# Two post-norm transformer layers, the first with routed and shared experts

A Trainium2 kernel in raw Bass, and a series of changes to it. Each change is traced through the code, then its result is given.

The kernel runs two post-norm transformer layers over four batches of 512 tokens: rotary attention followed by a shared expert and routed experts, then attention with biases followed by a ReLU MLP. Each engine has its own program; the tensor, scalar and vector engines walk the same step lists `a_steps` and `c_steps`, the sync and gpsimd programs only `c_steps`, each acting only on the steps that concern it. Most tensor-engine products pass through three rotating PSUM banks, 5 to 7: `take` waits on `unit_free`, `filled` waits on `unit_full`, and the engine that empties the bank increments `unit_free`. First-layer scores use banks 0 to 3 and attention outputs bank 4, each with semaphores of its own. DMAs on the sync engine load operands and pass parts through DRAM, and further semaphores such as `parts_ready`, `rope_done` and `s_ones` order the engines' accesses to SBUF.

## The inputs

The reference program's inputs, by name, type and shape:

~~~text
L0_attn_x: float32 [4, 512, 256]
L0_attn_q_kernel: float32 [256, 256]
L0_attn_k_kernel: float32 [256, 64]
L0_attn_v_kernel: float32 [256, 64]
L0_attn_out_kernel: float32 [256, 256]
L0_ffn_router_w: float32 [8, 256]
L0_ffn_gate_up_proj: float32 [8, 256, 1024]
L0_ffn_down_proj: float32 [8, 512, 256]
L0_ffn_shared_gate_w: float32 [256, 512]
L0_ffn_shared_up_w: float32 [256, 512]
L0_ffn_shared_down_w: float32 [512, 256]
L1_attn_W_qkv: float32 [768, 256]
L1_attn_b_qkv: float32 [768]
L1_attn_W_out: float32 [256, 256]
L1_attn_b_out: float32 [256]
L1_ffn_w_up_q: int32 [1024, 256]
L1_ffn_w_up_scale: float32 [1024, 4]
L1_ffn_b_up: float32 [1024]
L1_ffn_w_up_lora_a: float32 [256, 16]
L1_ffn_w_up_lora_b: float32 [16, 1024]
L1_ffn_w_down_q: int32 [256, 1024]
L1_ffn_w_down_scale: float32 [256, 16]
L1_ffn_b_down: float32 [256]
L1_ffn_w_down_lora_a: float32 [1024, 16]
L1_ffn_w_down_lora_b: float32 [16, 256]
~~~

## The kernel

This version passes the check below. Parts that the changes do not touch are left out, as marked.

~~~python
from contextlib import ExitStack
import numpy as np
import concourse.bass as bass
from concourse import mybir
F32 = mybir.dt.float32
BF16 = mybir.dt.bfloat16
I32 = mybir.dt.int32
U32 = mybir.dt.uint32
ALU = mybir.AluOpType
ACT = mybir.ActivationFunctionType
AX = mybir.AxisListType
P = 128
B = 4
S = 512
C = 256
NC_ = C // P
NT = S // P
TT = B * NT
NH = 16
HD = C // NH
KV0 = 4
QK0 = C + KV0 * HD
QKV0 = C + 2 * KV0 * HD
E = 8
FE = 512
NF = FE // P
MT = TT + E - 1
HID = 1024
NK = HID // P
RANK = 16
BLOCK = 64
HG = NH // 4
STACK = 6 * HD
UNITS = 3
WIDE = 4
OPENING = ("max", 0)
LN_EPS = 1e-5
RMS_EPS = 1e-6
NEG = -1e30
MAXES = [(qt, h, 4 // (qt + 1) if qt < 2 else 1) for half in range(2) for qt in range(NT)
         for h in range(NH // 2 * half, NH // 2 * (half + 1), 4 // (qt + 1) if qt < 2 else 1)]
A_START = """X0 X1 Q0 Q1 Q2 Q3 rp0 rp1 +X0 +X1 V0 T0 rp2 T1 T2 +Q0 +Q1 +Q2 +Q3 +rp0 +rp1 +rp2"""
A_FIRST = """.rw0 | | | | | +T0 .F0 | >X0 | +T1 | +T2 | .F1 | >X1 | | | .F2 | | |"""
A_SECOND = """-F3 .V0 +Q0 | -P0 | -P1 +Q1 | +Q2 | +Q3 | .F0 +rp0 +rp1 +rp2 | -N0 -N1 | -R0 -Sg0 | -Sg1
-Sg2 -Sg3 | +T0 -Su0 .F1 | +T1 +T2 | -Su1 -Su2 | -Su3 | .F2 | -D0 | -D1 |"""
A_THIRD = """-F3 .V0 +X0 +X1 | +Q0 -P0 | -P1 | +Q1 | +Q2 | .F0 +Q3 +rp0 +rp1 +rp2 | -N0 -N1 | | -Sg0
-Sg1 -R0 -Sg2 -Sg3 | -Su0 .F1 | +T0 | +T1 +T2 -Su1 | -Su2 | -Su3 .F2 | -D0 | -D1 |"""
A_LAST = """.V0 -F3 | | -P0 | -P1 | | .F0 | -N0 | -N1 | -R0 | .F1 | | | | .F2 | | |"""
A_END = """-F3 =Sg0 =Sg1 -P0 -P1 =Sg2 =Sg3 =Su0 -N0 -N1 =Su1 -R0 =Su2 RK0 =Su3 rs0 =D0 -Sg0 =D1 ID0 re0 -Sg1 -Su0 -Su1"""
C_START = """Wb0 Wat0 Wat1 Wat2 *Sg2 *Sg3 *Su2 *Su3 Wq0 Wq1 Wq2 Wo0 cL0 cL1 cE0 *D0 *D1 cX0 cX1 +cL0 +cL1 cQ0 cQ1 cK0 cQ2
cK1 cQ3 cK2 cV0 cK3 cV1 +cE0 Wu0 Wu1 Wu2 Wu3 +cX0 +cX1 +cQ0 +cK0 m m m m +cQ1 +cK1 m m m m m m +cQ2 +cK2 m m m m m m
+cQ3 +cK3 m m m m m m m m m m m m m m m m m m Wd0 m m Wd1 m m Wd2 m m Wd3 m m m m cm0 +cV0 cM0 +cV1"""
C_FIRST = """Wul0 Wdl0 +m +m | Wul1 Wdl1 +m +m +m | Wul2 Wdl2 +m +m +m | Wul3 Wdl3 +m +m +m | .cF0 +m +m | +m +m +m +m | +m +m +m +m
| +m +m +m +m | .cF1 +m +m | +m +m +m +m | +m +m +m +m | +m +m +m +m +m | .cF2 +m +m +m +m | +cm0 +cM0 | >cL0 | >cL1 >cE0 |"""
C_SECOND = """-cF3 +cX0 | -cP0 +cX1 +cQ0 | +cK0 -cP1 +cQ1 | +cK1 +cQ2 | .cF0 +cQ3 +cK2 =cO0 +cK3 | +cV0 +cV1 =cO1
# ... lines 56 to 58 left out
C_THIRD = """-cF3 +cX0 | -cP0 +cX1 +cQ0 | +cK0 -cP1 +cQ1 | +cK1 +cQ2 | .cF0 +cQ3 +cK2 =cO0 +cK3 | +cV0 +cV1 =cO1
# ... lines 60 to 62 left out
C_LAST = """-cF3 | -cP0 | -cP1 | =cO0 | .cF0 =cO1 -cN0 -cN1 | -cH0 -cH1 | -cH2 | -cH3 | .cF1 -cH4 | -cH5 |  |
-cH6 | .cF2 -cH7 | -cD0 | -cD1 | -cO0 |"""
C_END = """-cF3 =cD2 -cP0 -cP1 =cD3 -cN0 -cI0 -cI1 -cI2 -cI3 -cI4 -cN1 -cI5 -cI6 -cI7 =cO1 -cI8 -cI9
-cI10 -cI11 -cD0 -cI12 -cI13 -cD1 -cI14 -cI15 -cO0 -cD2 -cD3 -cO1"""
DVE_ONLY = ("rp", "rs", "re", "V", "F", "cF", "cK", "cL", "cE", "cm", "cO")
# ... lines 68 to 98 left out
def a_order():
    return (expand(A_START, 0, [0]) + attention_order([A_FIRST, A_SECOND, A_THIRD, A_LAST], "att")
            + expand(A_END, B, [0]))
def c_order():
    return (expand(C_START, 0, [0]) + attention_order([C_FIRST, C_SECOND, C_THIRD, C_LAST], "catt")
            + expand(C_END, B, [0]))
def post_ln_layers(nc, ins, out):
# ... lines 106 to 108 left out
    with ExitStack() as ctx:
        words = (nc.sbuf_bytes_remaining() if callable(nc.sbuf_bytes_remaining) else nc.sbuf_bytes_remaining) // 32 * 8 - 8
        arena = ctx.enter_context(nc.sbuf_tensor("arena", [P, words], F32))
        ps = ctx.enter_context(nc.psum_tensor("ps", [P, 8, 512], F32))
        top = [0]
        def place(shape, dt=F32):
            n = int(np.prod(shape)) * (2 if dt == BF16 else 4)
            n = (n + 31) // 32 * 8
            at = top[0]
            top[0] += n
            assert top[0] <= words, (top[0] * 4, words * 4)
            ap = arena[:, at:at + n]
            if dt != F32:
                ap = ap.bitcast(dt)
            ap = ap[:, 0:int(np.prod(shape))]
            if len(shape) > 1:
                names = "abcd"[:len(shape)]
                ap = ap.rearrange(f"p ({' '.join(names)}) -> p {' '.join(names)}",
                                  **{x: s for x, s in zip(names[1:], shape[1:])})
            return ap
# ... lines 129 to 252 left out
        ck_stack = place([2, NH, S], BF16)
        k_one_rows = arena[STACK:STACK + 2, k_one_at:top[0]]
        assert top[0] <= dn_at
        top[0] = dn_at
        cv_aug = place([2, NT, NH, 2 * HD])
        hid_t = place([NK, S])
        assert top[0] <= after_dn
        top[0] = zone
        bv_b = place([C])
        bo_b = place([C])
        bd_b = place([C])
        yrow = place([NT, C])
        c_x_t = place([NC_, S])
        c_a_t = place([NC_, S])
        c_x3_t = place([NC_, S])
        y2 = place([NT, C])
        mneg = place([NT, NH])
        mparts = place([NT, 2, NH], BF16)
        m_t = place([S], BF16)
        cattn = place([S])
        cresid = place([S])
        cresid_first = c_x3_t[:, 0, :]
        assert top[0] <= zone_end, (top[0], zone_end)
        top[0] = raw_at
        cparts = place([2, 3, S], BF16)
        qf = [place([S])]
        cprobs = place([2, 4, S])
        co_sb = place([HG, S])
        assert top[0] <= raw_end
# ... lines 282 to 285 left out
        qscr = nc.dram_tensor("q_stacks_dram", [B, 2, 6, P, S], BF16).ap()
        kscr = nc.dram_tensor("k_stack_dram", [B, 6, KV0 * HD, S], BF16).ap()
        cscr = nc.dram_tensor("stacks_dram", [B, 2, 2, 6, P, S], BF16).ap()
        xs_dram = nc.dram_tensor("xs_dram", [TT * P, C], F32).ap()
        yg_dram = nc.dram_tensor("yg_dram", [MT * P, C], F32).ap()
        def sem(name):
            return ctx.enter_context(nc.semaphore(name))
        s_ident = sem("identity_loaded")
        s_const = sem("rope_tables_and_triangle_loaded")
        s_small = sem("small_operands_loaded")
        s_x = [sem(f"x_loaded{b}") for b in range(B)]
        s_w0 = sem("attn_weights_loaded")
        s_w1 = sem("shared_weights_loaded")
        s_gu = sem("gate_up_loaded")
        s_dn = sem("down_loaded")
        s_xs = sem("xs_in_dram")
        hot_ready = sem("one_hots_ready")
        s_ones = sem("ones_ready")
        unit_full = [sem(f"unit_full{i}") for i in range(UNITS)]
        unit_free = [sem(f"unit_free{i}") for i in range(UNITS)]
        rope_done = sem("rope_done")
        v_ready = sem("v_ready")
        part1 = sem("part1_ready")
        parts_ready = sem("parts_ready")
        s_scr = [sem(f"parts_in_dram{i}") for i in range(2)]
        s_stack = [sem(f"stacks_loaded{i}") for i in range(2)]
        s_stack2 = [sem(f"last_q_stacks_loaded{i}") for i in range(2)]
        s_full = [sem(f"scores_full{i}") for i in range(2)]
        exp_done = [sem(f"exp_done{i}") for i in range(2)]
        masked = sem("probs_masked")
        pv_done = sem("pv_done")
        o_evac = sem("o_evacuated")
        at_ready = sem("attention_rows_ready")
# ... lines 319 to 363 left out
        def yrow_of(b):
            return c_a_t.rearrange("p c (h n) -> p (c h) n", n=C) if b == 1 else yrow
        def h_of(b, f):
            if b < B - 1:
                return h_t[:, f, :]
            return h_last[:, f, :] if f < NF // 2 else hid_t[:, f - NF // 2, :]
        def qk_columns(i):
            return slice(C, QK0) if i == 0 else slice(P * (i - 1), P * i)
        def qk_width(i):
            return KV0 * HD if i == 0 else P
        def bank(step):
            return ps[:, 8 - UNITS + unit_no[step] % UNITS, :]
        def take(pe, step):
            if step[:2] == OPENING:
                if step[2] >= WIDE:
                    pe.wait_ge(max_free[step[2] % WIDE], step[2] // WIDE)
                return ps[:, step[2] % WIDE, :]
            u = unit_no[step]
            if u >= UNITS:
                pe.wait_ge(unit_free[u % UNITS], u // UNITS)
            return ps[:, 8 - UNITS + u % UNITS, :]
        def filled(eng, step):
            if step[:2] == OPENING:
                eng.wait_ge(max_full[step[2] % WIDE], step[2] // WIDE + 1)
                return ps[:, step[2] % WIDE, :]
            u = unit_no[step]
            eng.wait_ge(unit_full[u % UNITS], u // UNITS + 1)
            return ps[:, 8 - UNITS + u % UNITS, :]
        def consumed(eng, step):
            if step[:2] == OPENING:
                eng.wait_ge(max_free[step[2] % WIDE], step[2] // WIDE + 1)
                return
            u = unit_no[step]
            eng.wait_ge(unit_free[u % UNITS], u // UNITS + 1)
        def full_of(step):
            if step[:2] == OPENING:
                return max_full[step[2] % WIDE]
            return unit_full[unit_no[step] % UNITS]
        def free_of(step):
            if step[:2] == OPENING:
                return max_free[step[2] % WIDE]
            return unit_free[unit_no[step] % UNITS]
        block = ctx.enter_context(nc.Block())
        head0, headc = NT * HG, NT * HG
        @block.sync
        def _(sp):
            x_rows = ins["x"].rearrange("b (t p) c -> b p t c", p=P)
            sp.dma_start(ident, ins["ident"]).then_inc(s_ident, 16)
            sp.dma_start(x_sb[:, 0:NT, :], x_rows[0]).then_inc(s_x[0], 16)
            sp.dma_start(w_qkv[:, :, 0:C], ins["q_kernel"].rearrange("(c p) n -> p c n", p=P)).then_inc(s_w0, 16)
            sp.dma_start(w_qkv[:, :, C:QK0], ins["k_kernel"].rearrange("(c p) n -> p c n", p=P)).then_inc(s_w0, 16)
            sp.dma_start(w_qkv[:, :, QK0:QKV0], ins["v_kernel"].rearrange("(c p) n -> p c n", p=P)).then_inc(s_w0, 16)
            for dst, name in ((cosb, "cos"), (sinb, "sin"), (upper, "upper")):
                sp.dma_start(dst, ins[name]).then_inc(s_const, 16)
            for dst, src in ((w_o, ins["out_kernel"].rearrange("(c p) n -> p c n", p=P)), (tok_id, ins["tok_id"]),
                             (n_rw[0:E], ins["router_w"]), (iotae, ins["iotae"]), (iotaj, ins["iotaj"]),
# ... lines 420 to 426 left out
            def layer0_parts(b, i):
                w = qk_width(i)
                for j in range(3):
                    if i == 0:
                        dst, src = kscr[b], parts[0:w, 0, 0:3 - j, :]
                    else:
                        dst, src = qscr[b, i - 1], parts[0:w, i % 2, j:j + 1, :].to_broadcast([w, 3 - j, S])
                    sp.dma_start(dst[(0, 3, 5)[j]:(3, 5, 6)[j]].rearrange("r p n -> p r n"), src).then_inc(s_scr[i % 2], 16)
# ... lines 435 to 452 left out
            def gate_up_load(experts):
                for e in experts:
                    sp.dma_start(gu[:, e, :, :], ins["gate_up_proj"][e].rearrange("(c p) n -> p c n", p=P))\
                      .then_inc(s_gu, 16)
            def xs_store(b):
                sp.wait_ge(xs_ready, b + 1)
                sp.dma_start(xs_dram[S * b:S * (b + 1), :].rearrange("(t p) c -> p t c", p=P), xs).then_inc(s_xs, 16)
# ... lines 460 to 492 left out
            def y_store(j, half):
                sp.wait_ge(y_sb, j + 1)
                sp.dma_start(yg_dram[bass.ds(j * P, P), :], yg[:, half, :]).then_inc(y_st[half], 16)
# ... lines 496 to 502 left out
            for dst, src in ((bv_b, ins["b_qkv"][2 * C:3 * C]), (bo_b, ins["b_out"]), (bd_b, ins["b_down"])):
                sp.dma_start(dst, src.rearrange("(a n) -> a n", a=1).to_broadcast([P, C])).then_inc(s_bias, 16)
            sp.dma_start(k_one_rows, ins["bf16_ones"]).then_inc(kones, 16)
            for step in c_steps:
# ... lines 507 to 537 left out
        def _(pe):
            def transposes(step, pieces):
                dst = take(pe, step)
                for col, src, idn, rows in pieces:
                    n = src.shape[0]
                    last = nc.tensor.transpose(dst[0:rows, col:col + n], src, idn)
                last.then_inc(full_of(step), 1)
            def products(step, groups):
                dst = take(pe, step)
                for (rows, lo, hi), pairs in groups:
                    for n, (a, w) in enumerate(pairs):
                        last = nc.tensor.matmul(dst[0:rows, lo:hi], a, w, start=(n == 0), stop=(n == len(pairs) - 1))
                last.then_inc(full_of(step), 1)
            def cols(t):
                return slice(P * t, P * (t + 1))
            def shared_expert(step):
                n, b, i = step
                if n == "D":
                    for f in range(NF):
                        consumed(pe, ("Su", b, f))
                    products(step, [((P, C * t, C * (t + 1)), [(h_of(b, f)[:, cols(2 * i + t)], s_down[:, f, :])
                                                              for f in range(NF)]) for t in range(2)])
                else:
                    pe.wait_ge(s_w1, 48)
                    w = s_gate if n == "Sg" else s_up
                    products(step, [((P, 0, S), [(w[:, c, cols(i)], x1_of[b][:, c, :]) for c in range(2)])])
            def xg_turn(j, half, n, i):
                pe.wait_ge(xg_in[half], 16 * (i + 1))
                if n:
                    pe.wait_ge(xgt_sb, j)
                for c in range(2):
                    last = nc.tensor.transpose(ps[:, 4, cols(c)], xg[:, half, cols(c)], ident)
                last.then_inc(xgt_ps, 1)
            pe.wait_ge(s_ident, 16)
            for step in a_steps:
                n, b, i = step
                if n == "rw":
                    pe.wait_ge(s_small, 96)
                    transposes(step, [(E * c, n_rw[0:E, cols(c)], ident[0:E, 0:E], P) for c in range(2)])
                elif n == "X":
                    pe.wait_ge(s_x[b], 16)
                    transposes(step, [(P * (2 * t + c), x_sb[:, NT * b + 2 * i + t, cols(c)], ident, P)
                                for t in range(2) for c in range(2)])
                elif n == "Q":
                    consumed(pe, ("X", b, 0))
                    consumed(pe, ("X", b, 1))
                    pe.wait_ge(s_w0, 48)
                    products(step, [((P, 0, QKV0), [(x_t[:, c, cols(i)], w_qkv[:, c, :]) for c in range(2)])])
                elif n == "T":
                    pe.wait_ge(rope_done, 3 * b + i + 1)
                    transposes(step, [(P * t, rot[:, t, qk_columns(i)], ident, qk_width(i)) for t in range(NT)])
                elif n == "attS":
                    hg, kt = i // NT, i % NT
                    if i == 0:
# ... lines 592 to 631 left out
                elif n == "RK":
                    consumed(pe, ("R", B - 1, 0))
                    pe.wait_ge(topped, 2 * B)
                    pe.wait_ge(s_const, 48)
                    pe.wait_ge(s_ones, 2)
                    flat = onehot.rearrange("p t e -> p (t e)")
                    products(step, [((P, 0, P), [(upper, flat)]), ((P, P, 2 * P), [(ones, flat)])])
# ... lines 639 to 646 left out
            def gate_or_up(j, half, n, up, e):
                if not up:
                    pe.wait_ge(xgt_sb, j + 1)
                    if n >= 2:
                        pe.wait_ge(h_done, j - 1)
                for c in range(2):
                    last = nc.tensor.matmul(ps[:, 2 * half + up, :], xg_t[:, half, c, :],
                                            gu[:, e, c, FE * up:FE * (up + 1)], start=(c == 0), stop=(c == 1))
                last.then_inc(u_full if up else g_full, 1)
            def h_turn(j, half, n):
                pe.wait_ge(h_done, j + 1)
                if n:
                    pe.wait_ge(ht_sb, j)
                for f in range(NF):
                    last = nc.tensor.transpose(ps[:, 5, cols(f)], hh[:, half, cols(f)], ident)
                last.then_inc(ht_ps, 1)
            def down(j, half, n, e):
                pe.wait_ge(ht_sb, j + 1)
                if n >= 2:
                    pe.wait_ge(y_sb, j - 1)
                for f in range(NF):
                    last = nc.tensor.matmul(ps[:, 6 + half, 0:C], hh_t[:, half, f, :], dn[:, e, f, :],
                                            start=(f == 0), stop=(f == NF - 1))
                last.then_inc(y_full, 1)
            def expert(j):
                return pe.value_load(ej_i[0:1, bass.ds(j, 1)], min_val=0, max_val=E - 1)
# ... lines 673 to 679 left out
            def tile_body(j, half, n, i, last=0):
                if last < 2:
                    e1 = expert(j + 1)
                    gate_or_up(j + 1, 1 - half, n + 1, 0, e1)
                h_turn(j, half, n)
                if last < 1:
                    xg_turn(j + 2, half, n + 2, i)
                if last < 2:
                    gate_or_up(j + 1, 1 - half, n + 1, 1, e1)
                down(j, half, n, expert(j))
# ... lines 690 to 699 left out
            for step in c_steps:
# ... lines 701 to 801 left out
                elif n == "cI":
                    half, k = i // NK, i % NK
                    consumed(pe, ("cN", b, half))
                    tok = slice(C * half, C * half + C)
                    products(step, [((P, 0, C), [(w_up[:, c, cols(k)], c_x3_t[:, c, tok]) for c in range(2)])])
                elif n == "cD":
                    for k in range(NK):
                        consumed(pe, ("cI", b, NK * (i // 2) + k) if ("cI", b, 0) in unit_no else ("cH", b, k))
                    products(step, [((P, 0, C), [(hid_t[:, k, cols(i)], w_dn[:, k, :]) for k in range(NK)])])
        @block.scalar
        def _(act):
            copy = ACT.Copy
            for step in a_steps:
                n, b, i = step
                if n == "Q":
                    if i == 0 and b:
                        act.wait_ge(parts_ready, 3 * b)
                        act.wait_ge(v_ready, b)
                    src = filled(act, step)
                    nc.scalar.activation(rot[:, i, 0:C], src[:, 0:C], ACT.Square, accum_out=ss[:, 0, i:i + 1])
                    nc.scalar.activation(rot[:, i, C:QK0], src[:, C:QK0], ACT.Square, accum_out=ss[:, 1, i:i + 1])
                    nc.scalar.activation(qkv[:, i, :], src[:, 0:QKV0], copy).then_inc(free_of(step), 1)
                elif n == "T":
                    if 3 * b + i >= 2:
                        act.wait_ge(s_scr[i % 2], 96 * b if i == 0 else 48 * b if i == 1 else 96 * b + 48)
                    src = filled(act, step)
                    w = qk_width(i)
                    nc.scalar.activation(parts[0:w, i % 2, 0, :], src[0:w, :], copy).then_inc(part1, 1)
                elif n == "attS":
                    if head0 * b + i >= 2:
                        act.wait_ge(pv_done, head0 * b + i - 1)
                    probs = (probs0, probs1)[i % 2]
                    for p in range(2):
                        act.wait_ge(s_full[p], head0 * b + i + 1)
                        nc.scalar.activation(probs[:, 2 * p:2 * p + 2, :], ps[:, 2 * p:2 * p + 2, :], ACT.Exp)\
                          .then_inc(exp_done[p], 1)
                elif n == "attP" and i % NT == NT - 1:
                    act.wait_ge(pv_done, head0 * b + i + 1)
                    if b and i == NT - 1:
                        act.wait_ge(at_ready, 2 * b)
                    nc.scalar.activation(o_sb[:, i // NT, :], ps[:, 4, :], copy).then_inc(o_evac, 1)
                elif n in ("X", "N"):
                    dst = {"X": x_t, "N": x1_of[b]}[n]
                    src = filled(act, step).rearrange("p (t c n) -> p t c n", t=2, c=2)
                    nc.scalar.activation(dst[:, :, 2 * P * i:2 * P * (i + 1)].rearrange("p c (t n) -> p t c n", t=2),
                                         src, copy).then_inc(free_of(step), 1)
                elif n == "R":
                    act.wait_ge(topped, 2 * b + 1)
                    nc.scalar.activation(score_e, top8[:, :, 0], ACT.Exp, scale=-1.0).then_inc(exp_sc, 1)
                elif n == "Sg":
                    src = filled(act, step)
                    if 0 < b < B - 1 and i == 0:
                        filled(act, ("D", b - 1, 0))
                        filled(act, ("D", b - 1, 1))
                    nc.scalar.activation(h_of(b, i), src, ACT.Silu).then_inc(free_of(step), 1)
            def silu_tile(j, half, n):
                act.wait_ge(g_full, j + 1)
                if n >= 2:
                    act.wait_ge(h_done, j - 1)
                nc.scalar.activation(sg[:, half, :], ps[:, 2 * half, :], ACT.Silu).then_inc(sg_ready, 1)
            def ht_tile(j, half, n):
                act.wait_ge(ht_ps, j + 1)
                if n >= 2:
                    act.wait_ge(y_full, j - 1)
                nc.scalar.activation(hh_t[:, half, :, :].rearrange("p f n -> p (f n)"), ps[:, 5, :], copy)\
                  .then_inc(ht_sb, 1)
# ... lines 868 to 878 left out
            for step in c_steps:
                n, b, i = step
                if n == "Sg":
                    nc.scalar.activation(h_of(b, i), filled(act, step), ACT.Silu).then_inc(free_of(step), 1)
                elif n in ("Wq", "Wo"):
                    dst = w1_qkv[:, :, 2 * P * i:2 * P * (i + 1)] if n == "Wq" else w1_o
                    src = filled(act, step).rearrange("p (r c n) -> p r c n", r=2, c=2)
                    nc.scalar.activation(dst.rearrange("p c (r n) -> p r c n", r=2), src, copy).then_inc(free_of(step), 1)
                elif n == "Wu":
                    c, half = i // 2, i % 2
                    nc.scalar.activation(w_up[:, c, 512 * half:512 * half + 512], filled(act, step), copy)\
                      .then_inc(free_of(step), 1)
                elif n == "Wd":
                    nc.scalar.activation(w_dn[:, 2 * i:2 * i + 2, :].rearrange("p r n -> p (r n)"), filled(act, step), copy)\
                      .then_inc(free_of(step), 1)
                elif n == "cL" and b == 0 and i == 0:
                    act.wait_ge(y_full, MT)
# ... lines 896 to 899 left out
                elif n in ("cX", "cN"):
                    dst = {"cX": c_x_t, "cN": c_x3_t}[n]
                    src = filled(act, step).rearrange("p (t c n) -> p t c n", t=2, c=2)
                    nc.scalar.activation(dst[:, :, 2 * P * i:2 * P * (i + 1)].rearrange("p c (t n) -> p t c n", t=2),
                                         src, copy).then_inc(free_of(step), 1)
                elif n == "cQ":
                    src = filled(act, step)
# ... lines 907 to 912 left out
                    for dst in (qf[i % 2], cparts[:, i % 2, 0, :]):
                        w = 2 * (i % 2) + i // 2
                        last = nc.scalar.activation(dst, src, ACT.Identity, bias=b_qk[:, w:w + 1],
                                                    scale=1.0 if i % 2 else 0.25)
                    last.then_inc(free_of(step), 1)
                elif n == "cattS":
                    kt = i % NT
# ... lines 920 to 925 left out
                elif n == "cM":
                    src = filled(act, step).bitcast(BF16)
                    if b:
                        act.wait_ge(s_m, 32 * b)
                    nc.scalar.activation(m_t[0:2 * NH, :], src[0:2 * NH, 0:S], copy).then_inc(free_of(step), 1)
                elif n == "cI":
                    half, k = i // NK, i % NK
                    nc.scalar.activation(hid_t[:, k, C * half:C * half + C], filled(act, step)[:, 0:C], ACT.Relu,
                                         bias=b_up[:, k:k + 1]).then_inc(free_of(step), 1)
                elif n == "cH":
                    nc.scalar.activation(hid_t[:, i, :], filled(act, step), ACT.Relu, bias=b_up[:, i:i + 1])\
                      .then_inc(free_of(step), 1)
        @block.vector
        def _(v):
            done = [0]
            def link(ins_):
                done[0] += 1
                ins_.then_inc(dve, 1)
                v.wait_ge(dve, done[0])
            def tick(ins_):
                done[0] += 1
                ins_.then_inc(dve, 1)
            def settle():
                v.wait_ge(dve, done[0])
            def rsqrt(x, y, t):
                link(nc.vector.tensor_scalar(y.bitcast(I32), x.bitcast(I32), -0.5, float(0x5F3759DF), ALU.mult, ALU.add))
                for _ in range(3):
                    link(nc.vector.tensor_tensor(t, y, y, ALU.mult))
                    link(nc.vector.scalar_tensor_tensor(out=t, in0=t, scalar=-0.5, in1=x, op0=ALU.mult, op1=ALU.mult))
                    link(nc.vector.scalar_tensor_tensor(out=y, in0=t, scalar=1.5, in1=y, op0=ALU.add, op1=ALU.mult))
            def stats(i, rows):
                for t in range(2):
                    tick(nc.vector.bn_stats(st[:, 2 * i + t, :], rows[:, t, :]))
# ... lines 959 to 985 left out
            def norm_step(b, i, dst, rows, done_sem, halves):
                stats(i, rows[:, 2 * i:2 * i + 2, :])
                if halves:
                    normalise(dst[:, 2 * i:2 * i + 2, :], rows[:, 2 * i:2 * i + 2, :], 2 * i, 2 * i + 2, done_sem, 2 * b + i + 1)
                elif i:
                    normalise(dst, rows, 0, NT, done_sem, 2 * b + 2)
            def rows_of(hg, turned, rows_t, norm, r, ready, n):
                by_q = turned.rearrange("p (k r) -> p k r", r=2 * HD)
                link(nc.vector.reciprocal(r, by_q[:, :, HD]))
                half = norm.rearrange("p (k r) -> p k r", r=2 * HD)[:, :, HD * (hg % 2):HD * (hg % 2 + 1)]
                link(nc.vector.tensor_tensor(half, by_q[:, :, 0:HD], r.unsqueeze(2).to_broadcast([P, S // (2 * HD), HD]),
                                             ALU.mult))
                if hg % 2:
                    nc.vector.transpose(rows_t[:, hg // 2, :], norm).then_inc(ready, 1)
                    v.wait_ge(ready, n + hg // 2 + 1)
            def shared_expert(step):
                n, b, i = step
                src = filled(v, step)
                if n == "Su":
                    consumed(v, ("Sg", b, i))
                    nc.vector.tensor_tensor(h_of(b, i), src, h_of(b, i), ALU.mult).then_inc(free_of(step), 1)
                else:
                    rows = x_sb[:, NT * b + 2 * i:NT * b + 2 * i + 2, :]
                    v.wait_ge(xs_ready, b + 1)
                    nc.vector.tensor_tensor(rows, src.rearrange("p (t n) -> p t n", t=2), rows, ALU.add)\
                        .then_inc(free_of(step), 1)
            def xgt_tile(j, half, n):
                v.wait_ge(xgt_ps, j + 1)
                if n >= 2:
                    v.wait_ge(u_full, j - 1)
                nc.vector.tensor_copy(xg_t[:, half, :, :].rearrange("p c n -> p (c n)"), ps[:, 4, 0:C]).then_inc(xgt_sb, 1)
            nc.vector.memset(ones, 1.0).then_inc(s_ones, 1)
            nc.vector.memset(v_aug, 1.0).then_inc(s_ones, 1)
            v.wait_ge(s_ones, 2)
            v.wait_ge(s_ident, 16)
            v.wait_ge(s_const, 48)
            tick(nc.vector.tensor_copy(identb, ident))
            link(nc.vector.tensor_scalar(negmask, upper, NEG, None, ALU.mult))
            for step in a_steps:
                n, b, i = step
                if n == "rw":
                    nc.vector.tensor_copy(rw_t, filled(v, step)[:, 0:2 * E].rearrange("p (c e) -> p c e", c=2))\
                      .then_inc(free_of(step), 1)
                elif n == "rp":
                    if i == 0:
                        for t in range(NT):
                            consumed(v, ("Q", b, t))
                        tick(nc.vector.tensor_scalar(rs_a[:, 0:NT], ss[:, 0, :], 1.0 / C, RMS_EPS, ALU.mult, ALU.add))
                        tick(nc.vector.tensor_scalar(rs_a[:, NT:2 * NT], ss[:, 1, :], 1.0 / (KV0 * HD), RMS_EPS, ALU.mult, ALU.add))
                        settle()
                        rsqrt(rs_a, rs_q, rs_b)
                        link(nc.vector.tensor_scalar(rs_q[:, 0:NT], rs_q[:, 0:NT], 0.25, None, ALU.mult))
                    hh2 = HD // 2
                    n_h = qk_width(i) // HD
                    x = qkv[:, :, qk_columns(i)].rearrange("p t (d h) -> p t d h", d=HD)
                    r = rot[:, :, qk_columns(i)].rearrange("p t (d h) -> p t d h", d=HD)
                    tick(nc.vector.tensor_tensor(r[:, :, 0:hh2, :], x[:, :, hh2:HD, :],
                                                 sinb[:, :, 0:hh2].unsqueeze(3).to_broadcast([P, NT, hh2, n_h]), ALU.mult))
                    tick(nc.vector.tensor_tensor(r[:, :, hh2:HD, :], x[:, :, 0:hh2, :],
                                                 sinb[:, :, hh2:HD].unsqueeze(3).to_broadcast([P, NT, hh2, n_h]), ALU.mult))
                    settle()
                    link(nc.vector.tensor_tensor(x, x, cosb.unsqueeze(3).to_broadcast([P, NT, HD, n_h]), ALU.mult))
                    flat = rot[:, :, qk_columns(i)]
                    link(nc.vector.tensor_tensor(flat, flat, qkv[:, :, qk_columns(i)], ALU.add))
                    norm = rs_q[:, NT:2 * NT] if i == 0 else rs_q[:, 0:NT]
# ... lines 1051 to 1058 left out
                elif n == "T":
# ... lines 1060 to 1065 left out
                    nc.vector.tensor_tensor(resid[0:w], src[0:w, :], pt[:, 0, :], ALU.subtract)\
                      .then_inc(free_of(step), 1)
                    consumed(v, step)
                    link(nc.vector.tensor_copy(pt[:, 1, :], resid[0:w]))
# ... lines 1070 to 1076 left out
                elif n == "P":
                    tiles = x_sb[:, NT * b:NT * b + NT, :]
                    rows = tiles[:, 2 * i:2 * i + 2, :]
                    src = filled(v, step).rearrange("p (t n) -> p t n", t=2)
                    nc.vector.tensor_tensor(rows, src, rows, ALU.add).then_inc(free_of(step), 1)
                    consumed(v, step)
                    norm_step(b, i, tiles, tiles, x1_ready, False)
                elif n == "R":
                    src = filled(v, step)[:, 0:NT * E].rearrange("p (t e) -> p t e", e=E)
                    nc.vector.tensor_copy(logits, src).then_inc(free_of(step), 1)
                    consumed(v, step)
                    for t in range(NT):
# ... lines 1089 to 1098 left out
                    nc.vector.tensor_tensor(onehot[:, NT * b:NT * b + NT, :], iotae.unsqueeze(1).to_broadcast([P, NT, E]),
                                            idxf.to_broadcast([P, NT, E]), ALU.is_equal).then_inc(topped, 1)
                    v.wait_ge(exp_sc, b + 1)
                    link(nc.vector.tensor_scalar(score, score_e, 1.0, None, ALU.add))
# ... lines 1103 to 1115 left out
                elif n == "RK":
                    src = filled(v, step)
                    flat = "p t e -> p (t e)"
                    tick(nc.vector.tensor_copy(rank.rearrange(flat), src[:, 0:P]))
                    nc.vector.tensor_copy(cnt_a.rearrange(flat), src[:, P:2 * P]).then_inc(free_of(step), 1)
                    consumed(v, step)
                    settle()
# ... lines 1123 to 1170 left out
                elif n == "ID":
                    src = filled(v, step)
                    link(nc.vector.tensor_scalar(id_hi, src[:, 0:MT], float(P), None, ALU.mult))
                    nc.vector.tensor_tensor(ids, src[:, 24:24 + MT], id_hi, ALU.add).then_inc(free_of(step), 1)
            def h_tile(j, half, n):
                v.wait_ge(sg_ready, j + 1)
                v.wait_ge(u_full, j + 1)
                if n >= 2:
                    v.wait_ge(ht_ps, j - 1)
                nc.vector.tensor_tensor(hh[:, half, :], ps[:, 2 * half + 1, :], sg[:, half, :], ALU.mult).then_inc(h_done, 1)
            def y_tile(j, half, n, i):
                v.wait_ge(y_full, j + 1)
                if n >= 2:
                    v.wait_ge(y_st[half], 16 * i)
                nc.vector.tensor_copy(yg[:, half, :], ps[:, 6 + half, 0:C]).then_inc(y_sb, 1)
            xgt_tile(1, 1, 1)
            h_tile(0, 0, 0)
# ... lines 1188 to 1204 left out
            for step in c_steps:
                n, b, i = step
                if n in ("Su", "D"):
                    shared_expert(step)
                elif n == "Wat":
                    dst = ua_t if i == 0 else da_t[:, 512 * (i - 1):512 * i]
                    w = C if i == 0 else 512
                    nc.vector.tensor_copy(dst[0:RANK, :], filled(v, step)[0:RANK, 0:w]).then_inc(free_of(step), 1)
                elif n == "Wb":
                    src = filled(v, step)
                    tick(nc.vector.tensor_copy(b_up, src[:, 4:4 + NK]))
                    nc.vector.tensor_copy(b_qk, src[:, 0:4]).then_inc(free_of(step), 1)
                    consumed(v, step)
                    nc.vector.tensor_scalar(b_qk[:, 0:2], b_qk[:, 0:2], 0.25, None, ALU.mult).then_inc(bqk_ready, 1)
                elif n == "Wul":
                    c, half = i // 2, i % 2
                    consumed(v, ("Wu", 0, i))
                    dst = w_up[:, c, 512 * half:512 * half + 512]
                    nc.vector.tensor_tensor(dst, filled(v, step), dst, ALU.add).then_inc(free_of(step), 1)
                elif n == "Wdl":
                    consumed(v, ("Wd", 0, i))
                    dst = w_dn[:, 2 * i:2 * i + 2, :].rearrange("p r n -> p (r n)")
                    nc.vector.tensor_tensor(dst, filled(v, step), dst, ALU.add).then_inc(free_of(step), 1)
                elif n == "cL":
                    tiles = x_sb[:, NT * b:NT * b + NT, :]
                    rows = tiles[:, 2 * i:2 * i + 2, :]
                    if b == B - 1:
                        consumed(v, ("D", b, i))
                    v.wait_ge(gathered[b % 2], 16 * NT * (b // 2 + 1))
                    link(nc.vector.tensor_tensor(rows, rows, yrow_of(b)[:, 2 * i:2 * i + 2, :], ALU.add))
                    stats(i, rows)
                elif n == "cE":
                    tiles = x_sb[:, NT * b:NT * b + NT, :]
                    normalise(tiles, tiles, 0, NT, x2_ready, 2 * b + 2)
                elif n == "cK" and b != 1:
                    s = i % 2
                    consumed(v, ("cQ", b, i))
# ... lines 1242 to 1248 left out
                elif n == "cV":
# ... lines 1250 to 1254 left out
                    for t in range(2):
                        last = nc.vector.tensor_tensor(cv_aug[:, b % 2, 2 * i + t, :, 0:HD], src[:, t, :, :],
                                                       bv_b.rearrange("p (h d) -> p h d", d=HD), ALU.add)
                        if t == 0:
                            tick(last)
                    last.then_inc(free_of(step), 1)
                    if b == 0:
                        continue
# ... lines 1263 to 1265 left out
                elif n == "max":
# ... lines 1267 to 1270 left out
                    nc.vector.tensor_reduce(mneg[:, qt, h0:h0 + nh],
                                            filled(v, step)[:, 0:nh * w].rearrange("p (h n) -> p h n", n=w),
                                            AX.X, ALU.max, negate=True).then_inc(free_of(step), 1)
                elif n == "cm":
                    for i in range(len(MAXES) - (UNITS if b else WIDE), len(MAXES)):
# ... lines 1276 to 1278 left out
                elif n == "cF":
                    v.wait_ge(pv_done, head0 * B + headc * b + NT * (i + 1))
                    nc.vector.transpose(co_sb[:, i, :], ps[:, 4, :]).then_inc(o_evac, 1)
                    v.wait_ge(o_evac, HG * (B + b) + i + 1)
                    rows_of(i, co_sb[:, i, :], c_a_t, cattn, rden, cat_ready, 2 * b)
                elif n == "cP":
# ... lines 1285 to 1288 left out
                    src = filled(v, step).rearrange("p (t n) -> p t n", t=2)
                    nc.vector.tensor_tensor(rows, src, rows, ALU.add).then_inc(free_of(step), 1)
                    consumed(v, step)
                    norm_step(b, i, tiles, tiles, x3_ready, b == B - 1)
# ... lines 1293 to 1297 left out
                elif n == "cD":
                    row = x_sb[:, NT * b + i, :]
                    nc.vector.tensor_tensor(row, filled(v, step)[:, 0:C], row, ALU.add).then_inc(free_of(step), 1)
                    consumed(v, step)
                elif n == "cO":
# ... lines 1303 to 1306 left out
        def _(pool):
# ... lines 1308 to 1323 left out
            pool.wait_ge(s_nat, 16 * 10)
            nc.gpsimd.tensor_scalar(n_up, n_up.bitcast(I32), 7.5, None, ALU.subtract).then_inc(poolc, 1)
            pool.wait_ge(poolc, 1)
            up4 = n_up.rearrange("p r (k j) -> p (r k) j", j=BLOCK)
            nc.gpsimd.tensor_tensor(up4, up4, n_ups.rearrange("p r k -> p (r k)").unsqueeze(2)
                                    .to_broadcast([P, NK * C // BLOCK, BLOCK]), ALU.mult).then_inc(deq, 1)
            pool.wait_ge(deq, 1)
            nc.gpsimd.tensor_scalar(n_dn, n_dn.bitcast(I32), 7.5, None, ALU.subtract).then_inc(poolc, 1)
            pool.wait_ge(poolc, 2)
            dn4 = n_dn.rearrange("p r (k j) -> p (r k) j", j=BLOCK)
            nc.gpsimd.tensor_tensor(dn4, dn4, n_dns.rearrange("p r k -> p (r k)").unsqueeze(2)
                                    .to_broadcast([P, 2 * HID // BLOCK, BLOCK]), ALU.mult).then_inc(deq, 1)
            pool.wait_ge(deq, 2)
            pool.wait_ge(y_st[0], 16 * (MT // 2 + 1))
            pool.wait_ge(y_st[1], 16 * (MT // 2))
            pool.wait_ge(y_full, MT)
            def gather(b):
                for t in range(NT):
                    nc.gpsimd.indirect_dma_start(out=yrow_of(b)[:, t, :], out_offset=None, in_=yg_dram,
                                                 in_offset=bass.IndirectOffsetOnAxis(ap=slot_i[:, NT * b + t:NT * b + t + 1],
                                                                                     axis=0)).then_inc(gathered[b % 2], 16)
            gather(0)
            gather(1)
            for step in c_steps:
# ... lines 1348 to 1351 left out
                if n == "cV" and b == 0:
                    consumed(pool, ("cX", 0, i))
                    pool.wait_ge(s_bias, 48)
                    rows = x_sb[:, 2 * i:2 * i + 2, :]
                    nc.gpsimd.tensor_tensor(rows, rows, bo_b.unsqueeze(1).to_broadcast([P, 2, C]), ALU.add).then_inc(o_bias, 1)
                if n == "cK" and b == 1:
                    t = i % 2
# ... lines 1359 to 1374 left out
_NAMES = {
# ... lines 1376 to 1384 left out
def shape_constants():
# ... lines 1386 to 1392 left out
    def tiled(a):
        return np.ascontiguousarray(a.reshape(NT, P, HD).transpose(1, 0, 2))
    i = np.arange(P)
    return {
        "bf16_ones": np.full((2, NH * S), 0x3F803F80, np.uint32).view(f),
        "ident": np.eye(P, dtype=f), "upper": (i[:, None] < i[None, :]).astype(f), "cos": tiled(cos), "sin": tiled(sin),
        "iotap": np.tile(np.arange(P, dtype=f), (P, 1)), "iotae": np.tile(np.arange(E, dtype=f), (P, 1)), "tok_id": np.ascontiguousarray(np.arange(TT * P, dtype=f).reshape(TT, P).T), "iotaj": np.tile(np.arange(24, dtype=f), (P, 1)),
    }
def build(nc, arrays):
    args = {n: nc.dram_tensor(f"in_{n}", a.shape, mybir.dt.from_np(a.dtype), kind="ExternalInput").ap()
            for n, a in arrays.items()}
    out = nc.dram_tensor("out_0", (B, S, C), F32, kind="ExternalOutput").ap()
    post_ln_layers(nc, args, out)
# ... lines 1406 to 1427 left out
~~~

## The check

Each version is built for the chip and then run in the instruction-level simulator with its race detector on. The run must end, and the outputs must be finite and agree with the reference within bounds. A version can fail by a data race (a PSUM bank conflict among them), a semaphore race, a deadlock, NaN or inf, wrong values, a read of memory that it has not written, or a refusal by the build. The simulator fills memory that was never written with NaN and refuses most reads of bytes that still belong to an earlier tile.

## Change 1, to the kernel above

~~~diff
--- before.py
+++ after.py
@@ -39,7 +39,7 @@
 NEG = -1e30
 MAXES = [(qt, h, 4 // (qt + 1) if qt < 2 else 1) for half in range(2) for qt in range(NT)
          for h in range(NH // 2 * half, NH // 2 * (half + 1), 4 // (qt + 1) if qt < 2 else 1)]
-A_START = """X0 X1 Q0 Q1 Q2 Q3 rp0 rp1 +X0 +X1 V0 T0 rp2 T1 T2 +Q0 +Q1 +Q2 +Q3 +rp0 +rp1 +rp2"""
+A_START = """X0 X1 Q0 Q1 Q2 Q3 rp0 rp1 +X0 +X1 V0 T0 T1 rp2 +Q0 +Q1 T2 +Q2 +Q3 +rp0 +rp1 +rp2"""
 A_FIRST = """.rw0 | | | | | +T0 .F0 | >X0 | +T1 | +T2 | .F1 | >X1 | | | .F2 | | |"""
 A_SECOND = """-F3 .V0 +Q0 | -P0 | -P1 +Q1 | +Q2 | +Q3 | .F0 +rp0 +rp1 +rp2 | -N0 -N1 | -R0 -Sg0 | -Sg1
 -Sg2 -Sg3 | +T0 -Su0 .F1 | +T1 +T2 | -Su1 -Su2 | -Su3 | .F2 | -D0 | -D1 |"""
@@ -303,6 +303,7 @@
         s_ones = sem("ones_ready")
         unit_full = [sem(f"unit_full{i}") for i in range(UNITS)]
         unit_free = [sem(f"unit_free{i}") for i in range(UNITS)]
+        squared = sem("first_squares_done")
         rope_done = sem("rope_done")
         v_ready = sem("v_ready")
         part1 = sem("part1_ready")
@@ -568,9 +569,22 @@
                 for c in range(2):
                     last = nc.tensor.transpose(ps[:, 4, cols(c)], xg[:, half, cols(c)], ident)
                 last.then_inc(xgt_ps, 1)
+            def keep_clock(n):
+                for _ in range(n):
+                    nc.tensor.matmul(ps[:, 0, :], ones, ones.unsqueeze(1).to_broadcast([P, NT, P]), start=True, stop=True)
+            pe.wait_ge(s_ones, 1)
+            for _ in range(2):
+                for g in range(4):
+                    strip = ones[32 * g:32 * (g + 1), :]
+                    nc.tensor.matmul(ps[:, g, :], strip, strip.unsqueeze(1).to_broadcast([32, NT, P]), start=True, stop=True)
+            keep_clock(2)
             pe.wait_ge(s_ident, 16)
             for step in a_steps:
                 n, b, i = step
+                if step == ("T", 0, 0):
+                    keep_clock(8)
+                elif step == ("attS", 0, 0):
+                    keep_clock(5)
                 if n == "rw":
                     pe.wait_ge(s_small, 96)
                     transposes(step, [(E * c, n_rw[0:E, cols(c)], ident[0:E, 0:E], P) for c in range(2)])
@@ -817,6 +831,12 @@
                     if i == 0 and b:
                         act.wait_ge(parts_ready, 3 * b)
                         act.wait_ge(v_ready, b)
+                    if b == 0:
+                        consumed(act, step)
+                        nc.scalar.activation(rot[:, i, 0:C], qkv[:, i, 0:C], ACT.Square, accum_out=ss[:, 0, i:i + 1])
+                        nc.scalar.activation(rot[:, i, C:QK0], qkv[:, i, C:QK0], ACT.Square, accum_out=ss[:, 1, i:i + 1])\
+                          .then_inc(squared, 1)
+                        continue
                     src = filled(act, step)
                     nc.scalar.activation(rot[:, i, 0:C], src[:, 0:C], ACT.Square, accum_out=ss[:, 0, i:i + 1])
                     nc.scalar.activation(rot[:, i, C:QK0], src[:, C:QK0], ACT.Square, accum_out=ss[:, 1, i:i + 1])
@@ -1018,18 +1038,22 @@
             nc.vector.memset(v_aug, 1.0).then_inc(s_ones, 1)
             v.wait_ge(s_ones, 2)
             v.wait_ge(s_ident, 16)
-            v.wait_ge(s_const, 48)
-            tick(nc.vector.tensor_copy(identb, ident))
-            link(nc.vector.tensor_scalar(negmask, upper, NEG, None, ALU.mult))
             for step in a_steps:
                 n, b, i = step
-                if n == "rw":
+                if n == "Q" and b == 0:
+                    nc.vector.tensor_copy(qkv[:, i, :], filled(v, step)[:, 0:QKV0]).then_inc(free_of(step), 1)
+                elif n == "rw":
+                    tick(nc.vector.tensor_copy(identb, ident))
+                    link(nc.vector.tensor_scalar(negmask, upper, NEG, None, ALU.mult))
                     nc.vector.tensor_copy(rw_t, filled(v, step)[:, 0:2 * E].rearrange("p (c e) -> p c e", c=2))\
                       .then_inc(free_of(step), 1)
                 elif n == "rp":
                     if i == 0:
                         for t in range(NT):
                             consumed(v, ("Q", b, t))
+                        if b == 0:
+                            v.wait_ge(squared, NT)
+                            v.wait_ge(s_const, 48)
                         tick(nc.vector.tensor_scalar(rs_a[:, 0:NT], ss[:, 0, :], 1.0 / C, RMS_EPS, ALU.mult, ALU.add))
                         tick(nc.vector.tensor_scalar(rs_a[:, NT:2 * NT], ss[:, 1, :], 1.0 / (KV0 * HD), RMS_EPS, ALU.mult, ALU.add))
                         settle()
~~~

The change runs warm-up matmuls on the tensor engine, has the vector engine copy the first batch's Q products into `qkv`, delays `identb` and `negmask` to the `rw` step, and reorders `A_START`. Two things are to be checked: whether `identb` and `negmask` are written before any engine reads them, and whether the scalar engine's `parts_ready` wait at batch 1's `Q` can be met in the new order.

`identb` and `negmask` are now written in the vector engine's `rw` branch, behind `v.wait_ge(s_ident, 16)` ahead of the loop and `v.wait_ge(s_const, 48)` in `rp`. `a_order` expands all of `A_START` ahead of `A_FIRST`, which `.rw0` opens, and the tensor engine's `X` and `T` steps transpose with `ident`. No printed line of a start step reads either tile.

`A_START` now has `+Q0 +Q1` before `T2`. At ("Q", 1, 0) the scalar engine issues `act.wait_ge(parts_ready, 3 * b)`, so it needs 3, one for each `T` step of batch 0. Of the `T` steps that engine has run only `T0` and `T1` ahead of it, so `part1` stands at 2.

The vector engine has no work at `+Q0`, since its branch asks for `b == 0`, and comes to `T2`. There it subtracts `pt[:, 0, :]`, the part that the scalar engine's `T` line writes with `.then_inc(part1, 1)`. That third increment lies behind the scalar engine's wait, and the third `parts_ready` needs it. The tensor engine stops too: `+Q2`, three units after `+Q0`, needs the bank that `+Q0` would free.

Verdict: it deadlocks.

Result: the version deadlocked.

~~~text
DeadlockException: Deadlock detected!
simulate(): machine quiescent with 13 timeline(s) still parked — deadlock:
  Core 0: DVE waits for ACT, ACT waits for DVE.
  The program has branches, so an instruction said to be still to come may never run.
  Core 0: DVE is stuck at I-5831 (EventSemaphore, just before kernel.py:1090): part1_ready (Sem123) is 2 and must be >= 3. ACT I-4626 (Activation, kernel.py:849) would add 1, but comes 8 instructions after I-4616, where ACT is stuck; 9 more instructions would add to it.
  Core 0: ACT is stuck at I-4616 (EventSemaphore, just before kernel.py:841): parts_ready (Sem124) is 2 and must be >= 3. DVE I-5836 (TensorTensor, kernel.py:1094) would add 1, but comes 3 instructions after I-5831, where DVE is stuck; 9 more instructions would add to it.
[cut]
~~~

## Change 2, to the kernel above

~~~diff
--- before.py
+++ after.py
@@ -303,6 +303,7 @@
         s_ones = sem("ones_ready")
         unit_full = [sem(f"unit_full{i}") for i in range(UNITS)]
         unit_free = [sem(f"unit_free{i}") for i in range(UNITS)]
+        squared = sem("first_squares_done")
         rope_done = sem("rope_done")
         v_ready = sem("v_ready")
         part1 = sem("part1_ready")
@@ -568,9 +569,22 @@
                 for c in range(2):
                     last = nc.tensor.transpose(ps[:, 4, cols(c)], xg[:, half, cols(c)], ident)
                 last.then_inc(xgt_ps, 1)
+            def keep_clock(n):
+                for _ in range(n):
+                    nc.tensor.matmul(ps[:, 0, :], ones, ones.unsqueeze(1).to_broadcast([P, NT, P]), start=True, stop=True)
+            pe.wait_ge(s_ones, 1)
+            for _ in range(2):
+                for g in range(4):
+                    strip = ones[32 * g:32 * (g + 1), :]
+                    nc.tensor.matmul(ps[:, g, :], strip, strip.unsqueeze(1).to_broadcast([32, NT, P]), start=True, stop=True)
+            keep_clock(2)
             pe.wait_ge(s_ident, 16)
             for step in a_steps:
                 n, b, i = step
+                if step == ("T", 0, 0):
+                    keep_clock(8)
+                elif step == ("attS", 0, 0):
+                    keep_clock(5)
                 if n == "rw":
                     pe.wait_ge(s_small, 96)
                     transposes(step, [(E * c, n_rw[0:E, cols(c)], ident[0:E, 0:E], P) for c in range(2)])
~~~

The change declares the semaphore `squared` and adds tensor-engine matmuls on `ones`, before the step loop and ahead of two named steps, whose results are never used. Two things are to be checked: whether `s_ones` reaching 1 means that `ones` is fully written, and whether banks 0 to 3 of `ps` hold no live value when these matmuls write them.

The vector engine's program opens with `nc.vector.memset(ones, 1.0).then_inc(s_ones, 1)`; the memset of `v_aug` comes second. The Trainium skill's PSUM page calls VectorE's queue strict FIFO, so count 1 is that of `ones`, the only operand of the new matmuls. They carry no `then_inc`, and `squared` is only declared, so no count in the program moves.

Ahead of the loop `ps` holds nothing. A moving operand of `[P, NT, P]` gives 4 * 128 = 512 fp32 columns, one bank. Strip `g` writes bank `g`, so two different strips never share a bank, and `keep_clock` writes bank 0. `take` gives the start steps banks 8 - 3 + u % 3, that is 5 to 7.

The scalar engine first reads banks 0 to 3 at `attS`, behind `s_full[p]` >= 1. Both in-loop calls, at ("T", 0, 0) and just ahead of ("attS", 0, 0), precede the first scores in the tensor engine's program, and the skill's TensorE page has matmuls complete in program order. Those scores then replace the constants, just as each of a batch's 16 `attS` steps replaces the scores before it.

Verdict: it passes the check.

Result: the version passed the check.

## Change 3, on top of change 2

This one passes the check and is taken as given; a later change starts from it.

~~~diff
--- before.py
+++ after.py
@@ -39,7 +39,7 @@
 NEG = -1e30
 MAXES = [(qt, h, 4 // (qt + 1) if qt < 2 else 1) for half in range(2) for qt in range(NT)
          for h in range(NH // 2 * half, NH // 2 * (half + 1), 4 // (qt + 1) if qt < 2 else 1)]
-A_START = """X0 X1 Q0 Q1 Q2 Q3 rp0 rp1 +X0 +X1 V0 T0 rp2 T1 T2 +Q0 +Q1 +Q2 +Q3 +rp0 +rp1 +rp2"""
+A_START = """X0 X1 Q0 Q1 Q2 Q3 rp0 rp1 +X0 +X1 V0 T0 T1 rp2 T2 +Q0 +Q1 +Q2 +Q3 +rp0 +rp1 +rp2"""
 A_FIRST = """.rw0 | | | | | +T0 .F0 | >X0 | +T1 | +T2 | .F1 | >X1 | | | .F2 | | |"""
 A_SECOND = """-F3 .V0 +Q0 | -P0 | -P1 +Q1 | +Q2 | +Q3 | .F0 +rp0 +rp1 +rp2 | -N0 -N1 | -R0 -Sg0 | -Sg1
 -Sg2 -Sg3 | +T0 -Su0 .F1 | +T1 +T2 | -Su1 -Su2 | -Su3 | .F2 | -D0 | -D1 |"""
@@ -581,10 +581,6 @@
             pe.wait_ge(s_ident, 16)
             for step in a_steps:
                 n, b, i = step
-                if step == ("T", 0, 0):
-                    keep_clock(8)
-                elif step == ("attS", 0, 0):
-                    keep_clock(5)
                 if n == "rw":
                     pe.wait_ge(s_small, 96)
                     transposes(step, [(E * c, n_rw[0:E, cols(c)], ident[0:E, 0:E], P) for c in range(2)])
@@ -831,6 +827,12 @@
                     if i == 0 and b:
                         act.wait_ge(parts_ready, 3 * b)
                         act.wait_ge(v_ready, b)
+                    if b == 0:
+                        consumed(act, step)
+                        nc.scalar.activation(rot[:, i, 0:C], qkv[:, i, 0:C], ACT.Square, accum_out=ss[:, 0, i:i + 1])
+                        nc.scalar.activation(rot[:, i, C:QK0], qkv[:, i, C:QK0], ACT.Square, accum_out=ss[:, 1, i:i + 1])\
+                          .then_inc(squared, 1)
+                        continue
                     src = filled(act, step)
                     nc.scalar.activation(rot[:, i, 0:C], src[:, 0:C], ACT.Square, accum_out=ss[:, 0, i:i + 1])
                     nc.scalar.activation(rot[:, i, C:QK0], src[:, C:QK0], ACT.Square, accum_out=ss[:, 1, i:i + 1])
@@ -1032,18 +1034,22 @@
             nc.vector.memset(v_aug, 1.0).then_inc(s_ones, 1)
             v.wait_ge(s_ones, 2)
             v.wait_ge(s_ident, 16)
-            v.wait_ge(s_const, 48)
-            tick(nc.vector.tensor_copy(identb, ident))
-            link(nc.vector.tensor_scalar(negmask, upper, NEG, None, ALU.mult))
             for step in a_steps:
                 n, b, i = step
-                if n == "rw":
+                if n == "Q" and b == 0:
+                    nc.vector.tensor_copy(qkv[:, i, :], filled(v, step)[:, 0:QKV0]).then_inc(free_of(step), 1)
+                elif n == "rw":
+                    tick(nc.vector.tensor_copy(identb, ident))
+                    link(nc.vector.tensor_scalar(negmask, upper, NEG, None, ALU.mult))
                     nc.vector.tensor_copy(rw_t, filled(v, step)[:, 0:2 * E].rearrange("p (c e) -> p c e", c=2))\
                       .then_inc(free_of(step), 1)
                 elif n == "rp":
                     if i == 0:
                         for t in range(NT):
                             consumed(v, ("Q", b, t))
+                        if b == 0:
+                            v.wait_ge(squared, NT)
+                            v.wait_ge(s_const, 48)
                         tick(nc.vector.tensor_scalar(rs_a[:, 0:NT], ss[:, 0, :], 1.0 / C, RMS_EPS, ALU.mult, ALU.add))
                         tick(nc.vector.tensor_scalar(rs_a[:, NT:2 * NT], ss[:, 1, :], 1.0 / (KV0 * HD), RMS_EPS, ALU.mult, ALU.add))
                         settle()
~~~

## Change 4, on top of change 3

~~~diff
--- before.py
+++ after.py
@@ -569,15 +569,6 @@
                 for c in range(2):
                     last = nc.tensor.transpose(ps[:, 4, cols(c)], xg[:, half, cols(c)], ident)
                 last.then_inc(xgt_ps, 1)
-            def keep_clock(n):
-                for _ in range(n):
-                    nc.tensor.matmul(ps[:, 0, :], ones, ones.unsqueeze(1).to_broadcast([P, NT, P]), start=True, stop=True)
-            pe.wait_ge(s_ones, 1)
-            for _ in range(2):
-                for g in range(4):
-                    strip = ones[32 * g:32 * (g + 1), :]
-                    nc.tensor.matmul(ps[:, g, :], strip, strip.unsqueeze(1).to_broadcast([32, NT, P]), start=True, stop=True)
-            keep_clock(2)
             pe.wait_ge(s_ident, 16)
             for step in a_steps:
                 n, b, i = step
~~~

The change removes `keep_clock`, the warm-up matmuls on `ones` and the tensor engine's early wait on `s_ones`, so that its program again opens with the wait on `s_ident`. Two things are to be checked: whether every remaining tensor-engine read of `ones` or `v_aug` is ordered after its memset, and whether no later step calls `keep_clock` or relies on what it left in `ps`.

`ones` is still an operand of `RK`, whose branch has `pe.wait_ge(s_ones, 2)`. The removed wait asked for 1, the count of the memset of `ones`; the memset of `v_aug` gives the second, so that wait never covered `v_aug`. What does cover it is the bank rotation. The vector engine passes `v.wait_ge(s_ones, 2)` before its loop and there copies each first-batch `Q` product with `.then_inc(free_of(step), 1)`. `Q0` is unit 2 and `Q3` unit 5, so `take` at `Q3` waits for `unit_free[2]` >= 5 // 3 = 1, the copy of `Q0`. From `Q3` on the tensor engine runs behind both memsets; until then it reads `x_sb`, `ident`, `x_t` and `w_qkv`.

The version it starts from calls `keep_clock` once, as `keep_clock(2)` ahead of the loop, and definition and call leave together. The removed matmuls put constants into banks 0 to 3 and carried no `then_inc`, so no `s_full` or `unit_full` count came from them. The loop's first write is `X0`, in bank 5; `products` opens every group with `start=(n == 0)`, and the kernel above passes with the same score steps and without these matmuls, so no sum depends on what they left.

Verdict: it passes the check.

Result: the version passed the check.

## Change 5, to the kernel above

~~~diff
--- before.py
+++ after.py
@@ -264,8 +264,10 @@
         yrow = place([NT, C])
         c_x_t = place([NC_, S])
         c_a_t = place([NC_, S])
+        c_x3_at = top[0]
         c_x3_t = place([NC_, S])
         y2 = place([NT, C])
+        cparts_first = arena[:, c_x3_at + S:top[0]].bitcast(BF16).rearrange("p (a j n) -> p a j n", a=2, j=3)
         mneg = place([NT, NH])
         mparts = place([NT, 2, NH], BF16)
         m_t = place([S], BF16)
@@ -403,6 +405,7 @@
             if step[:2] == OPENING:
                 return max_free[step[2] % WIDE]
             return unit_free[unit_no[step] % UNITS]
+        low_steps = [s for s in c_steps if s[0] in ("Wul", "Wdl")]
         block = ctx.enter_context(nc.Block())
         head0, headc = NT * HG, NT * HG
         @block.sync
@@ -1216,15 +1219,6 @@
                     nc.vector.tensor_copy(b_qk, src[:, 0:4]).then_inc(free_of(step), 1)
                     consumed(v, step)
                     nc.vector.tensor_scalar(b_qk[:, 0:2], b_qk[:, 0:2], 0.25, None, ALU.mult).then_inc(bqk_ready, 1)
-                elif n == "Wul":
-                    c, half = i // 2, i % 2
-                    consumed(v, ("Wu", 0, i))
-                    dst = w_up[:, c, 512 * half:512 * half + 512]
-                    nc.vector.tensor_tensor(dst, filled(v, step), dst, ALU.add).then_inc(free_of(step), 1)
-                elif n == "Wdl":
-                    consumed(v, ("Wd", 0, i))
-                    dst = w_dn[:, 2 * i:2 * i + 2, :].rearrange("p r n -> p (r n)")
-                    nc.vector.tensor_tensor(dst, filled(v, step), dst, ALU.add).then_inc(free_of(step), 1)
                 elif n == "cL":
                     tiles = x_sb[:, NT * b:NT * b + NT, :]
                     rows = tiles[:, 2 * i:2 * i + 2, :]
~~~

The change adds the view `cparts_first` over part of `c_x3_t` and all of `y2`, adds the list `low_steps`, and deletes the vector engine's `Wul` and `Wdl` branches. Two things are to be checked: whether `cparts_first` matches its region in size and disturbs no live data there, and whether some engine still adds each `Wul` and `Wdl` product and increments its `unit_free`.

`c_x3_t` takes 2 * 512 = 1024 words and `y2` takes 4 * 256 = 1024. The view runs from `c_x3_at + S` to `top[0]`, so 2048 - 512 = 1536 words, or 3072 bf16 elements, which is 2 * 3 * 512. `cresid_first` is the 512 words below it. The diff only names the view; no instruction touches memory through it.

`C_FIRST` still begins `Wul0 Wdl0 +m +m`, and `low_steps` is a Python list that emits nothing. The deleted branches held the `then_inc(free_of(step), 1)` of these steps. Let `Wul0` be unit u: `Wdl0` is u + 1, ("max", 1, 0) is u + 2 and ("max", 1, 1) is u + 3, in the bank of `Wul0`. `take` there needs (u + 3) // 3 frees of that bank, and without `Wul0` there is one fewer.

The vector engine passes both `W` steps, reduces ("max", 1, 0), then waits in `filled` for ("max", 1, 1), which the tensor engine never starts. The scalar engine then waits on the tensor engine too. The low-rank sums also vanish from `w_up` and `w_dn`, but the run stops before any output could show it.

Verdict: it deadlocks.

Result: the version deadlocked.

~~~text
DeadlockException: Deadlock detected!
simulate(): machine quiescent with 33 timeline(s) still parked — deadlock:
  core 0 I-2653: parked on DeviceAcquire { device: Engine { engine: PE, component: WAIT_STAGE }, role: OTHER, parts: DeviceParts { mask: 65535, mode: 0 } }
  core 0 I-2653: parked on SemWait { wait: SyncWait { sync_type: semaphore, id: 117, ant_name: Some("unit_free0"), wait_mode: sem_ge_imm, wait_value: Some(45), wait_reg: None }, receive_overhead_ns: 29 }
  core 0 I-2654: parked on DeviceAcquire { device: Engine { engine: PE, component: WAIT_STAGE }, role: OTHER, parts: DeviceParts { mask: 65535, mode: 0 } }
  core 0 I-2655: parked on DeviceAcquire { device: Engine { engine: PE, component: WAIT_STAGE }, role: OTHER, parts: DeviceParts { mask: 65535, mode: 0 } }
[cut]
~~~
